# A change to a kernel

A Trainium2 kernel in Tile. Each change is traced through the code before it is run; then its result is given, and at the end why.

## The inputs

From the reference program:

~~~python
kernel_name = 'mk_decoder_postln_d1_seqx_r4_25ef60'
~~~

The reference program's inputs, by name, type and shape:

~~~text
x: float32 [32, 256, 256]
ctx_1024: float32 [32, 256, 256]
L0_attn_W_in: float32 [1024, 256]
L0_attn_b_in: float32 [1024]
L0_attn_conv_w: float32 [512, 1, 3]
L0_attn_conv_b: float32 [512]
L0_attn_W_x: float32 [96, 512]
L0_attn_W_dt: float32 [512, 64]
L0_attn_b_dt: float32 [512]
L0_attn_A_log: float32 [512, 16]
L0_attn_W_out: float32 [256, 512]
L0_attn_b_out: float32 [256]
L0_xattn_w_q: float32 [256, 256]
L0_xattn_b_q: float32 [256]
L0_xattn_w_k: float32 [256, 256]
L0_xattn_b_k: float32 [256]
L0_xattn_w_v: float32 [256, 256]
L0_xattn_b_v: float32 [256]
L0_xattn_w_o: float32 [256, 256]
L0_xattn_b_o: float32 [256]
L0_ffn_w1: float32 [8, 256, 704]
L0_ffn_w3: float32 [8, 256, 704]
L0_ffn_w2: float32 [8, 704, 256]
~~~

## The kernel

This version passes the check below. Lines that stand in the diff are not repeated here, as marked.

~~~python
from contextlib import ExitStack
import concourse.bass as bass
import concourse.tile as tile
from concourse import mybir
from concourse.masks import make_identity
from concourse._compat import with_exitstack
F32 = mybir.dt.float32
AF = mybir.ActivationFunctionType
ALU = mybir.AluOpType
AX = mybir.AxisListType
PSUM = bass.MemoryType.PSUM
DRAM = bass.MemoryType.DRAM
P = 128
B, L, D = 32, 256, 256
DI, NS, DTR = 512, 16, 64
NDC = DI // P
CHUNK = 64
NL = 8
DL = 16
NQ = NS // NL
GB = 2
STRIP = DL * GB
# ... lines 23 to 34 stand in the diff
    nc = tc.nc
    cpool = ctx.enter_context(tc.tile_pool(name="const", bufs=1))
    dram = ctx.enter_context(tc.tile_pool(name="dram", bufs=1, space=DRAM))
    ident = cpool.tile([P, P], F32, name="ident")
    make_identity(nc, ident)
    power = cpool.tile([P, 2, 1], F32, name="power")
    nc.gpsimd.memset(power, -0.5)
    x2d = dram.tile([B, L, D], F32, name="x2d")
    def layernorm(pool, tiles):
        n = len(tiles)
        mv = pool.tile([P, n, 2], F32, tag="ln_mv", name="ln_mv")
        for i, t in enumerate(tiles):
            st = pool.tile([P, 6], F32, tag="ln_st", name="ln_st")
# ... lines 48 to 59 stand in the diff
                t, t, AF.Identity, bias=off[:, i, :], scale=rstd[:, i, :]
            )
    with ExitStack() as ph:
        ph.enter_context(tc.manual_schedule())
        wp = ph.enter_context(tc.tile_pool(name="w", bufs=1))
        keep = ph.enter_context(tc.tile_pool(name="keep", bufs=1))
# ... lines 66 to 78 stand in the diff
            nc.sync.dma_start(xs[b], a["x"][b].rearrange("(t p) d -> p t d", p=P))
        def load_ctx(b):
            cts[b] = unit2.tile([P, 2, L], F32, tag="ctxT", name=f"ctxT_{b}")
            nc.sync.dma_start(cts[b], a["ctxT"][b].rearrange("(k p) t -> p k t", p=P))
        load_x(0)
        def weight(name, rows, cols):
            t = wp.tile([P, rows // P, cols], F32, name=name)
            nc.sync.dma_start(t, a[name].rearrange("(k p) c -> p k c", p=P))
            return t
        def column(name, cols):
            t = wp.tile([P, cols], F32, name=name)
            nc.sync.dma_start(t, a[name])
            return t
        def row(name):
            t = wp.tile([P, D], F32, name=name)
            nc.sync.dma_start(t, a[name].partition_broadcast(P))
            return t
        w_in = weight("w_in", D, 2 * DI)
        b_in = column("b_in", 2 * NDC)
        conv_w = column("conv_w", NDC * 3)
        conv_b = column("conv_b", NDC)
        w_x = weight("w_x", DI, DTR + 2 * NS)
        w_dt = wp.tile([DTR, DI], F32, name="w_dt")
        nc.sync.dma_start(w_dt, a["w_dt"])
        b_dt = column("b_dt", NDC)
        a_neg = wp.tile([P, NJ, GB, NDC * NQ], F32, name="a_neg")
        src = a["a_log"].rearrange("(j r g) (k n) -> j g k r n", r=DL, g=GB, n=NL)
        for k in range(NDC * NQ):
            for j in range(NJ):
                for g in range(GB):
                    nc.sync.dma_start(a_neg[:, j, g, k : k + 1], src[j, g, k].unsqueeze(2))
        nc.scalar.activation(a_neg, a_neg, AF.Exp)
        nc.vector.tensor_scalar_mul(a_neg, a_neg, -1.0)
        b_out = row("b_out")
        w_k = weight("w_k", D, NG * P)
        b_k = column("b_k", NG)
        w_v = weight("w_v", D, D)
        w_out = weight("w_out", DI, D)
        w_q = weight("w_q", D, NG * P)
# ... lines 118 to 124 stand in the diff
        taps = keep.tile([P, NDC * 3, P], F32, name="taps")
        for i in range(NDC * 3):
            nc.vector.tensor_scalar_mul(taps[:, i, :], ident, conv_w[:, i : i + 1])
        das = []
        for i in range(3):
            t = keep.tile([P, GB, NQ, L], F32, name=f"da_{i}")
            nc.gpsimd.memset(t, 0.0)
            das.append(t)
        sel_y = keep.tile([P, GB, STRIP], F32, name="sel_y")
        nc.gpsimd.memset(sel_y, 0.0)
        for g in range(GB):
            at = sel_y[:, g].rearrange("p (r g) -> p g r", g=GB)[:, g]
            nc.gpsimd.memset(at, 1.0)
            for base, sign in ((0, 1), (NL - 1, -1)):
                nc.gpsimd.affine_select(
                    out=at,
                    in_=at,
                    compare_op=ALU.is_ge,
                    fill=0.0,
                    base=base,
                    pattern=[[-sign * NL, DL]],
                    channel_multiplier=sign,
                )
        sel_b = keep.tile([DTR + NS, NQ, P], F32, name="sel_b")
        nc.gpsimd.memset(sel_b, 0.0)
        nc.gpsimd.affine_select(
            out=sel_b.rearrange("k q (r n) -> k q r n", n=NL),
            in_=sel_b.rearrange("k q (r n) -> k q r n", n=NL),
            compare_op=ALU.not_equal,
            fill=1.0,
            base=-DTR,
            pattern=[[-NL, NQ], [0, DL], [-1, NL]],
            channel_multiplier=1,
        )
        v = keep.tile([P, 2, H, 32], F32, name="v")
        nc.gpsimd.memset(v, 0.0)
# ... lines 161 to 166 stand in the diff
        nc.vector.tensor_copy(bv, b_v.to_broadcast([P, 2, P]))
        ps = bank("ps_bv")
        for k in range(2):
            nc.tensor.matmul(ps[:, :D], bv[:, k, :], w_o[:, k, :], start=(k == 0), stop=(k == 1))
        nc.vector.tensor_tensor(b_o, ps[:, :D], b_o, ALU.add)
        def transposes(src):
            ps = bank("ps_tr").rearrange("p (k t n) -> p k t n", k=2, t=2)
            for k in range(2):
                for t in range(2):
                    nc.tensor.transpose(ps[:, k, t, :], src[:, t, k * P : (k + 1) * P], ident)
            return ps.rearrange("p k t n -> p k (t n)")
        def product(name, lefts, rights, halves=2):
            ps = bank(name).rearrange("p (j n) -> p j n", j=2)
            for j in range(halves):
                terms = list(zip(lefts(j), rights(j)))
                for k, (l, r) in enumerate(terms):
                    nc.tensor.matmul(
                        ps[:, j, :], l, r, start=(k == 0), stop=(k == len(terms) - 1)
                    )
# ... lines 186 to 198 stand in the diff
                    "ps_in",
                    lambda j: [
                        w_in[:, k, (2 * m2 + j) * P : (2 * m2 + j + 1) * P] for k in range(2)
# ... lines 202 to 213 stand in the diff
            sress[b] = sres
            for c in range(NDC):
                m = NDC + c
# ... lines 217 to 222 stand in the diff
                    lambda j: [taps[:, 3 * (2 * c2 + j) + k, :] for k in range(3)],
                    lambda j: [xpad[:, 2 * c2 + j, k : k + L] for k in range(3)],
                )
# ... lines 226 to 238 stand in the diff
                nc.tensor.matmul(
                    ps[:R], w_x[:, k, :], u[:, k, :], start=(k == 0), stop=(k == NDC - 1)
                )
# ... lines 242 to 251 stand in the diff
                    lambda j: [w_dt[:, (2 * c2 + j) * P : (2 * c2 + j + 1) * P]],
                    lambda j: [xp[:DTR]],
                )
                for c2 in range(2)
# ... lines 256 to 278 stand in the diff
            nc.sync.dma_start(dds[b][1].rearrange("(c p) t -> p c t", p=P), u)
            load_c(b)
        loads, c_bcs, b_bcs, das_of, bus, hs = {}, {}, {}, {}, {}, {}
        def load_step(i):
            b, k = divmod(i, NBLK)
            t = ldp.tile([P, 2, GB, L], F32, tag="ld", name=f"ld_{b}_{k}")
            for s in range(2):
                src = dds[b][s, k * STRIP : (k + 1) * STRIP].rearrange("(r g) t -> r (g t)", g=GB)
                nc.sync.dma_start(
                    t[:, s].rearrange("p g t -> p (g t)"),
                    src.unsqueeze(1).to_broadcast([DL, NL, GB * L]),
                )
            loads[i] = t
        def load_c(b):
            t = unit2.tile([P, NQ, L], F32, tag="c_bc", name=f"c_bc_{b}")
            for q in range(NQ):
                src = bcds[b][q * NL : (q + 1) * NL]
                nc.sync.dma_start(t[:, q], src.unsqueeze(0).to_broadcast([DL, NL, L]))
            c_bcs[b] = t
        def spread_b(b):
            t = ps_bu.tile([P, NQ, L], F32, tag="b_bc", name=f"b_bc_{b}")
            xp = xps.pop(b)
            for q in range(NQ):
                nc.tensor.matmul(
                    t[:, q, :], sel_b[:, q, :], xp[: DTR + NS], start=True, stop=True
                )
            b_bcs[b] = t
        def decay(i):
            k = i % NBLK
            c, j = k // NJ, k % NJ
            da = das_of[i] = das[i % len(das)]
            for g in range(GB):
                for q in range(NQ):
                    nc.scalar.activation(
                        da[:, g, q].rearrange("p (k t) -> p k t", t=CHUNK)[:, :, 1:],
                        loads[i][:, 0, g].rearrange("p (k t) -> p k t", t=CHUNK)[:, :, 1:],
                        AF.Exp,
                        scale=a_neg[:, j, g, c * NQ + q : c * NQ + q + 1],
                    )
        def inject(i):
            bu = bus[i] = ps_bu.tile([P, GB, NQ, L], F32, tag="bu", name="bu")
            nc.vector.tensor_tensor(
                bu,
                loads.pop(i)[:, 1].unsqueeze(2).to_broadcast([P, GB, NQ, L]),
                b_bcs[i // NBLK].unsqueeze(1).to_broadcast([P, GB, NQ, L]),
                ALU.mult,
            )
        def recur(i):
            h = hs[i] = hp.tile([P, GB, NQ, L], F32, tag="h", name="h")
            nc.vector.tensor_tensor_scan(
                h.rearrange("p g q t -> p (g q t)"),
                das_of.pop(i).rearrange("p g q t -> p (g q t)"),
                bus.pop(i).rearrange("p g q t -> p (g q t)"),
                0.0,
                op0=ALU.mult,
                op1=ALU.add,
            )
        def weigh(i):
            c_bc = c_bcs[i // NBLK].unsqueeze(1).to_broadcast([P, GB, NQ, L])
            nc.gpsimd.tensor_tensor(hs[i], hs[i], c_bc, ALU.mult)
        def reduce(i):
            y = bank("y")[:, :L]
            for g in range(GB):
                for q in range(NQ):
                    for j in range(NJ):
                        nc.tensor.matmul(
                            y[32 * j : 32 * j + 32, :],
                            sel_y[:, g, :],
                            hs[i - NJ + 1 + j][:, g, q, :],
                            start=(g == 0 and q == 0),
                            stop=(g == GB - 1 and q == NQ - 1),
                            tile_position=(0, 32 * j),
                            skip_group_check=True,
                        )
            for j in range(NJ):
                del hs[i - j]
            return y
        def gate(i, y):
            b, c = i // NBLK, i % NBLK // NJ
            if c == 0:
                ygs[b] = unit1.tile([P, NDC, L], F32, tag="yg", name=f"yg_{b}")
            nc.vector.tensor_tensor(ygs[b][:, c, :], y, sress[b][:, c, :], ALU.mult)
# ... lines 361 to 366 stand in the diff
                lambda t: [w_out[:, k, :] for k in range(NDC)],
            )
            def project(w, src, g2):
                return product(
                    "ps_qk",
                    lambda j: [w[:, k, (2 * g2 + j) * P : (2 * g2 + j + 1) * P] for k in range(2)],
                    lambda j: [src[:, k, :] for k in range(2)],
                )
            def biased(dst, bias, pss):
                for g in range(NG):
                    nc.scalar.activation(
                        dst[:, g, :], pss[g // 2][:, g % 2], AF.Identity, bias=bias[:, g : g + 1]
                    )
            pss = [project(w_k, ctxT, g2) for g2 in range(2)]
# ... lines 381 to 411 stand in the diff
                for t in range(2):
                    for j in range(4):
                        r = 32 * j
                        nc.tensor.matmul(
                            ss[j][:, t, :],
                            left[r : r + 32, g, t * P : (t + 1) * P],
                            right[r : r + 32, g, :],
                            start=True,
                            stop=True,
# ... lines 421 to 431 stand in the diff
                for j in range(2):
                    for t in range(2):
                        nc.tensor.transpose(ps[:, j, t, :], mpad[:, t, 2 * g2 + j, :], ident)
                pss.append(ps)
            yield
            for g2, ps in enumerate(pss):
                q2 = qT[:, 2 * g2 : 2 * g2 + 2, :]
# ... lines 439 to 456 stand in the diff
                            stop=(k == 1),
# ... lines 458 to 473 stand in the diff
                nc.vector.reciprocal(rec, o[:, :, :, DK : DK + 1])
                nc.vector.tensor_tensor(
                    att[:, :, g2 * HH : (g2 + 1) * HH, :],
                    o[:, :, :, :DK],
# ... lines 478 to 547 stand in the diff
                load_ctx(b)
                spread_b(b)
            if i + AHEAD < STEPS:
                load_step(i + AHEAD)
            if i + 2 < STEPS:
                decay(i + 2)
# ... lines 554 to 675 stand in the diff
        p = np.zeros((H, 32) + w.shape[1:], w.dtype)
        p[:, :DK] = w.reshape((H, DK) + w.shape[1:])
        return p
    def columns(v):
        v = v.reshape(-1, P, int(np.prod(v.shape[1:], dtype=int)))
        return v.transpose(1, 0, 2).reshape(P, -1)
    b_k = heads(i["L0_xattn_b_k"])
    b_k[:, DK] = 1.0
    return {
        "x": i["x"],
        "ctxT": i["ctx_1024"].transpose(0, 2, 1),
        "w_in": i["L0_attn_W_in"].T,
        "b_in": columns(i["L0_attn_b_in"]),
        "conv_w": columns(i["L0_attn_conv_w"]),
        "conv_b": columns(i["L0_attn_conv_b"]),
        "w_x": i["L0_attn_W_x"].T,
        "w_dt": i["L0_attn_W_dt"].T,
        "b_dt": columns(i["L0_attn_b_dt"]),
        "a_log": columns(i["L0_attn_A_log"]),
        "w_out": i["L0_attn_W_out"].T,
        "b_out": i["L0_attn_b_out"],
        "w_q": heads(i["L0_xattn_w_q"]).reshape(NG * P, D).T,
        "b_q": columns(heads(i["L0_xattn_b_q"]).reshape(-1)),
        "w_k": heads(i["L0_xattn_w_k"]).reshape(NG * P, D).T,
        "b_k": columns(b_k.reshape(-1)),
        "w_v": i["L0_xattn_w_v"].T,
        "b_v": i["L0_xattn_b_v"],
        "w_o": i["L0_xattn_w_o"].T,
        "b_o": i["L0_xattn_b_o"],
        "w1": i["L0_ffn_w1"],
        "w3": i["L0_ffn_w3"],
        "w2": i["L0_ffn_w2"],
    }
def kernel(**inputs):
    import numpy as np
    import concourse.bacc as bacc
    from concourse.bass_utils import run_bass_kernel_spmd
    nc = bacc.Bacc("TRN2", target_bir_lowering=False, num_devices=1)
    arrays, aps = {}, {}
    for name, v in _laid_out({k: np.asarray(v) for k, v in inputs.items()}).items():
        v = np.ascontiguousarray(v)
        arrays[f"in_{name}"] = v
        aps[name] = nc.dram_tensor(
            f"in_{name}", v.shape, mybir.dt.from_np(v.dtype), kind="ExternalInput"
        ).ap()
    out = nc.dram_tensor("out", (B, L, D), F32, kind="ExternalOutput").ap()
    with tile.TileContext(nc) as tc:
        decoder_kernel(tc, aps, out)
    r = run_bass_kernel_spmd(nc, [arrays], core_ids=[0])
    return r.results[0]["out"]
~~~

## The check

Each version is built for the chip and then run in the instruction-level simulator with its race detector on. The run must end, and the outputs must be finite and agree with the reference within bounds. A version can fail by a data race, a semaphore race, a deadlock, NaN or inf, wrong values, a read of memory that it has not written, or a refusal by the build. The simulator fills memory that was never written with NaN and refuses most reads of bytes that still belong to an earlier tile. Tile gives a tile its slot at its first write; tiles of one tag take their slots in the order in which the code first writes them, while other ready work may be reordered; a deadlock over slots is found when the kernel is built.

## Change 1, to the kernel above

~~~diff
--- before.py
+++ after.py
@@ -23,12 +23,16 @@
 NBLK = DI // STRIP
 NJ = P // STRIP
 STEPS = B * NBLK
-AHEAD = 5
+AHEAD = 4
+RING = 5
 H, DK = 16, 16
 NG = 4
 E, FF = 8, 704
 NFC = 6
 CT = L // E
+GE = P // CT
+UNITS = B // GE * (E // 2)
+LAG = 6
 EPS = 1e-5
 @with_exitstack
 def decoder_kernel(ctx: ExitStack, tc: tile.TileContext, a: dict, out: bass.AP):
@@ -48,12 +52,14 @@
             nc.vector.bn_stats(st, t)
             nc.vector.bn_aggr(mv[:, i, :], st)
         yield
+        yield
         rstd = pool.tile([P, n, 1], F32, tag="ln_rstd", name="ln_rstd")
         nc.gpsimd.tensor_scalar_add(rstd, mv[:, :, 1:2], EPS)
         nc.gpsimd.tensor_tensor(rstd, rstd, power[:, :n, :], ALU.pow)
         off = pool.tile([P, n, 1], F32, tag="ln_off", name="ln_off")
         nc.gpsimd.tensor_tensor(off, mv[:, :, 0:1], rstd, ALU.mult)
         nc.gpsimd.tensor_scalar_mul(off, off, -1.0)
+        yield
         yield
         for i, t in enumerate(tiles):
             nc.scalar.activation(
@@ -66,13 +72,15 @@
         unit1 = ph.enter_context(tc.tile_pool(name="unit1", bufs=1))
         unit2 = ph.enter_context(tc.tile_pool(name="unit2", bufs=2))
         unit3 = ph.enter_context(tc.tile_pool(name="unit3", bufs=3))
-        esp = ph.enter_context(tc.tile_pool(name="esp", bufs=6))
+        esp = ph.enter_context(tc.tile_pool(name="esp", bufs=4))
+        halves = ph.enter_context(tc.tile_pool(name="halves", bufs=2))
+        fw = ph.enter_context(tc.tile_pool(name="fw", bufs=3))
         ldp = ph.enter_context(tc.tile_pool(name="ldp", bufs=AHEAD + 1))
-        hp = ph.enter_context(tc.tile_pool(name="hp", bufs=7))
+        hp = ph.enter_context(tc.tile_pool(name="hp", bufs=6))
         small = ph.enter_context(tc.tile_pool(name="small", bufs=4))
         bcd = ph.enter_context(tc.tile_pool(name="bcd", bufs=2, space=DRAM))
         ps_bu = ph.enter_context(tc.tile_pool(name="ps_bu", bufs=1, space=PSUM))
-        ps_mm = ph.enter_context(tc.tile_pool(name="ps_mm", bufs=5, space=PSUM))
+        ps_mm = ph.enter_context(tc.tile_pool(name="ps_mm", bufs=RING, space=PSUM))
         xs, cts = {}, {}
         def load_x(b):
             xs[b] = unit3.tile([P, 2, D], F32, tag="x", name=f"x_{b}")
@@ -118,7 +126,7 @@
         b_q = column("b_q", NG)
         w_o = weight("w_o", D, D)
         b_o = row("b_o")
-        b_v = column_v = wp.tile([P, 2, 1], F32, name="b_v")
+        b_v = wp.tile([P, 2, 1], F32, name="b_v")
         nc.sync.dma_start(b_v, a["b_v"].rearrange("(k p o) -> p k o", p=P, o=1))
         xpad = keep.tile([P, NDC, L + 2], F32, name="xpad")
         nc.gpsimd.memset(xpad[:, :, :2], 0.0)
@@ -161,6 +169,15 @@
         nc.gpsimd.memset(v[:, :, :, DK : DK + 1], 1.0)
         mpad = keep.tile([P, 2, NG, P], F32, name="mpad")
         nc.gpsimd.memset(mpad, 0.0)
+        live = 0
+        def take(n):
+            nonlocal live
+            while live + n > RING:
+                yield
+            live += n
+        def done(n):
+            nonlocal live
+            live -= n
         def bank(name):
             return ps_mm.tile([P, 2 * L], F32, tag="mm", name=name)
         bv = unit1.tile([P, 2, P], F32, tag="xT", name="bv")
@@ -186,13 +203,12 @@
             return ps
         xps, dds, sress, bcds, ygs = {}, {}, {}, {}, {}
         def pre(b):
+            yield from take(1)
             ps = transposes(xs[b])
             yield
             xT = unit1.tile([P, 2, L], F32, tag="xT", name=f"xT_{b}")
             nc.scalar.copy(xT, ps)
-            nc.gpsimd.tensor_tensor(
-                xs[b], xs[b], b_out.unsqueeze(1).to_broadcast([P, 2, D]), ALU.add
-            )
+            done(1)
             yield
             def project(m2):
                 return product(
@@ -202,12 +218,18 @@
                     ],
                     lambda j: [xT[:, k, :] for k in range(2)],
                 )
+            yield from take(2)
             pss = [project(m2) for m2 in range(2)]
             yield
+            nc.gpsimd.tensor_tensor(
+                xs[b], xs[b], b_out.unsqueeze(1).to_broadcast([P, 2, D]), ALU.add
+            )
             for c in range(NDC):
                 nc.scalar.activation(
                     xpad[:, c, 2:], pss[c // 2][:, c % 2], AF.Identity, bias=b_in[:, c : c + 1]
                 )
+            done(2)
+            yield from take(2)
             pss = [project(m2) for m2 in range(2, 4)]
             yield
             sres = unit2.tile([P, NDC, L], F32, tag="sres", name=f"sres_{b}")
@@ -217,6 +239,8 @@
                 nc.scalar.activation(
                     sres[:, c, :], pss[c // 2][:, c % 2], AF.Identity, bias=b_in[:, m : m + 1]
                 )
+            done(2)
+            yield from take(2)
             pss = [
                 product(
                     "ps_conv",
@@ -226,13 +250,16 @@
                 for c2 in range(2)
             ]
             yield
+            expert_step(True)
             nc.scalar.activation(sres, sres, AF.Silu)
             u = unit1.tile([P, NDC, L], F32, tag="u", name=f"u_{b}")
             for c in range(NDC):
                 nc.scalar.activation(
                     u[:, c, :], pss[c // 2][:, c % 2], AF.Silu, bias=conv_b[:, c : c + 1]
                 )
-            yield
+            done(2)
+            yield
+            yield from take(1)
             ps = bank("ps_x")[:, :L]
             R = DTR + 2 * NS
             for k in range(NDC):
@@ -242,10 +269,12 @@
             yield
             xp = unit2.tile([P, L], F32, tag="xp", name=f"xp_{b}")
             nc.scalar.copy(xp[:R], ps[:R])
+            done(1)
             xps[b] = xp
             bcds[b] = bcd.tile([NS, L], F32, tag="bcd", name=f"bcd_{b}")
             nc.sync.dma_start(bcds[b], xp[DTR + NS : R])
             yield
+            yield from take(2)
             pss = [
                 product(
                     "ps_dt",
@@ -256,23 +285,28 @@
             ]
             yield
             z = unit1.tile([P, NDC, L], F32, tag="delta", name=f"delta_{b}")
-            e = unit1.tile([P, NDC, L], F32, tag="e", name=f"ez_{b}")
-            for dst, f in ((e, AF.Abs), (z, AF.Relu)):
-                for c in range(NDC):
+            es = [halves.tile([P, 2, L], F32, tag="e", name=f"ez_{b}") for _ in range(2)]
+            for c in range(NDC):
+                for dst, f in ((es[c // 2][:, c % 2, :], AF.Abs), (z[:, c, :], AF.Relu)):
                     nc.scalar.activation(
-                        dst[:, c, :], pss[c // 2][:, c % 2], f, bias=b_dt[:, c : c + 1]
+                        dst, pss[c // 2][:, c % 2], f, bias=b_dt[:, c : c + 1]
                     )
-            yield
-            nc.scalar.activation(e, e, AF.Exp, scale=-1.0)
-            lw = unit1.tile([P, NDC, L], F32, tag="lw", name=f"lw_{b}")
-            nc.scalar.activation(lw, e, AF.Ln, bias=1.0)
-            yield
-            nc.gpsimd.tensor_tensor(z, z, lw, ALU.add)
-            nc.gpsimd.tensor_scalar(lw, e, 1.0, -1.0, op0=ALU.add, op1=ALU.add)
-            yield
-            nc.gpsimd.tensor_tensor(e, e, lw, ALU.subtract)
-            nc.gpsimd.tensor_tensor(z, z, e, ALU.add)
-            yield
+            done(2)
+            yield
+            for e in es:
+                nc.scalar.activation(e, e, AF.Exp, scale=-1.0)
+            lws = [halves.tile([P, 2, L], F32, tag="lw", name=f"lw_{b}") for _ in range(2)]
+            for e, lw in zip(es, lws):
+                nc.scalar.activation(lw, e, AF.Ln, bias=1.0)
+            yield
+            yield
+            for c2, (e, lw) in enumerate(zip(es, lws)):
+                z2 = z[:, 2 * c2 : 2 * c2 + 2, :]
+                nc.gpsimd.tensor_tensor(z2, z2, lw, ALU.add)
+                nc.gpsimd.tensor_scalar(lw, e, 1.0, -1.0, op0=ALU.add, op1=ALU.add)
+                nc.gpsimd.tensor_tensor(e, e, lw, ALU.subtract)
+                nc.gpsimd.tensor_tensor(z2, z2, e, ALU.add)
+                yield
             dds[b] = bcd.tile([2, DI, L], F32, tag="dd", name=f"dd_{b}")
             nc.sync.dma_start(dds[b][0].rearrange("(c p) t -> p c t", p=P), z)
             nc.gpsimd.tensor_tensor(u, z, u, ALU.mult)
@@ -361,6 +395,7 @@
         def attn(b):
             yg = ygs.pop(b)
             ctxT = cts.pop(b)
+            yield from take(3)
             ps_out = product(
                 "ps_out",
                 lambda t: [yg[:, k, t * P : (t + 1) * P] for k in range(NDC)],
@@ -381,31 +416,44 @@
             yield
             x1 = unit1.tile([P, 2, D], F32, tag="x1", name=f"x1_{b}")
             nc.vector.tensor_tensor(x1, ps_out, xs.pop(b), ALU.add)
+            done(1)
             norm = layernorm(small, [x1[:, t, :] for t in range(2)])
             next(norm)
             kT = unit1.tile([P, NG, L], F32, tag="kT", name=f"kT_{b}")
             biased(kT, b_k, pss)
+            done(2)
             yield
             next(norm)
+            yield
+            next(norm)
+            yield
+            next(norm)
+            yield
+            next(norm, None)
+            yield from take(1)
             ps = product(
                 "ps_v",
                 lambda t: [ctxT[:, k, t * P : (t + 1) * P] for k in range(2)],
                 lambda t: [w_v[:, k, :] for k in range(2)],
             )
             yield
-            next(norm, None)
             nc.scalar.copy(v[:, :, :, :DK], ps.rearrange("p t (h d) -> p t h d", d=DK))
-            yield
+            done(1)
+            yield from take(1)
             ps = transposes(x1)
             yield
             x1T = unit1.tile([P, 2, L], F32, tag="x1T", name=f"x1T_{b}")
             nc.scalar.copy(x1T, ps)
-            nc.gpsimd.tensor_tensor(x1, x1, b_o.unsqueeze(1).to_broadcast([P, 2, D]), ALU.add)
-            yield
+            done(1)
+            yield
+            yield from take(2)
             pss = [project(w_q, x1T, g2) for g2 in range(2)]
             yield
             qT = unit1.tile([P, NG, L], F32, tag="qT", name=f"qT_{b}")
             biased(qT, b_q, pss)
+            done(2)
+            nc.gpsimd.tensor_tensor(x1, x1, b_o.unsqueeze(1).to_broadcast([P, 2, D]), ALU.add)
+            yield
             yield
             def scores(g, left, right):
                 ss = [bank("s").rearrange("p (t n) -> p t n", t=2) for _ in range(4)]
@@ -421,11 +469,14 @@
                         )
                 return ss
             for g in range(NG):
+                yield from take(4)
                 ss = scores(g, qT, kT)
                 yield
                 for j, s in enumerate(ss):
                     nc.vector.tensor_reduce(mpad[:, :, g, 32 * j + DK], s, AX.X, ALU.max)
-            yield
+                done(4)
+                yield
+            yield from take(2)
             pss = []
             for g2 in range(2):
                 ps = bank("ps_m").rearrange("p (j t n) -> p j t n", j=2, t=2)
@@ -439,18 +490,16 @@
                 nc.vector.tensor_tensor(
                     q2, q2, ps.rearrange("p j t n -> p j (t n)"), ALU.subtract
                 )
+            done(2)
             yield
             att = unit1.tile([P, 2, H, DK], F32, tag="att", name=f"att_{b}")
             HH = H // 2
-            oT = None
             def attend(g, ess):
-                nonlocal oT
-                if g % 2 == 0:
-                    oT = bank("ps_oT").rearrange("p (g n) -> p g n", g=2)
+                oT = bank("ps_oT")[:, :L]
                 for k in range(2):
                     for j in range(4):
                         nc.tensor.matmul(
-                            oT[32 * j : 32 * j + 32, g % 2, :],
+                            oT[32 * j : 32 * j + 32, :],
                             v[:, k, 4 * g + j, :],
                             ess[j][:, k, :],
                             start=(k == 0),
@@ -458,16 +507,16 @@
                             tile_position=(0, 32 * j),
                             skip_group_check=True,
                         )
-            def divide(g2, oT):
-                oS = unit1.tile([P, 2, L], F32, tag="oS", name="oS")
-                nc.scalar.copy(oS, oT)
-                yield
+                return oT
+            def divide(g2, oS):
+                yield from take(1)
                 ps = bank("ps_oB").rearrange("p (t j n) -> p t j n", t=2, j=2)
                 for t in range(2):
                     for j in range(2):
                         nc.tensor.transpose(
                             ps[:, t, j, :], oS[:, j, t * P : (t + 1) * P], ident
                         )
+                yield
                 yield
                 o = ps.rearrange("p t g (j c) -> p t (g j) c", c=32)
                 rec = small.tile([P, 2, HH, 1], F32, tag="rec", name="rec")
@@ -478,70 +527,213 @@
                     rec.to_broadcast([P, 2, HH, DK]),
                     ALU.mult,
                 )
-            last, div = None, iter(())
+                done(1)
+            last, oS = None, None
             for g in range(NG + 1):
+                yield from take((4 if g < NG else 0) + (1 if g else 0))
                 if g < NG:
                     ss = scores(g, kT, qT)
-                yield
-                next(div, None)
+                if g:
+                    oT = attend(g - 1, last)
+                yield
                 ess = []
                 if g < NG:
                     for s in ss:
                         es = esp.tile([P, 2, L], F32, tag="es", name="es")
                         nc.scalar.activation(es, s, AF.Exp, scale=1.0 / DK**0.5)
                         ess.append(es)
+                    done(4)
                 if last is not None:
-                    attend(g - 1, last)
-                    if g == 2:
-                        div = divide(0, oT)
+                    if g % 2:
+                        oS = unit1.tile([P, 2, L], F32, tag="x1T", name="oS")
+                    nc.scalar.copy(oS[:, (g - 1) % 2, :], oT)
+                    done(1)
                 last = ess
                 yield
-                next(div, None)
-            for _ in div:
-                pass
-            for _ in divide(1, oT):
-                yield
-            yield
+                if g and g % 2 == 0:
+                    yield from divide(g // 2 - 1, oS)
+                    yield
+            yield
+            yield from take(1)
             ps = transposes(att.rearrange("p t h d -> p t (h d)"))
             yield
-            aT = unit1.tile([P, 2, L], F32, tag="aT", name=f"aT_{b}")
+            aT = unit1.tile([P, 2, L], F32, tag="x1T", name=f"aT_{b}")
             nc.scalar.copy(aT, ps)
-            yield
+            done(1)
+            yield
+            yield from take(1)
             ps = product(
                 "ps_o",
                 lambda t: [aT[:, k, t * P : (t + 1) * P] for k in range(2)],
                 lambda t: [w_o[:, k, :] for k in range(2)],
             )
             yield
-            x2 = unit1.tile([P, 2, D], F32, tag="x2", name=f"x2_{b}")
-            nc.vector.tensor_tensor(x2, ps, x1, ALU.add)
-            for _ in layernorm(small, [x2[:, t, :] for t in range(2)]):
-                yield
-            yield
-            nc.sync.dma_start(x2d[b].rearrange("(t p) d -> p t d", p=P), x2)
+            yield
+            nc.vector.tensor_tensor(x1, ps, x1, ALU.add)
+            done(1)
+            for _ in layernorm(small, [x1[:, t, :] for t in range(2)]):
+                yield
+            yield
+            nc.sync.dma_start(x2d[b].rearrange("(t p) d -> p t d", p=P), x1)
+        FS = [(e, f) for e in range(2) for f in range(NFC - 1)] + [(e, NFC - 1) for e in range(2)]
+        FULL = len(FS) - 2
+        REST = FF - (NFC - 1) * P
+        w13s, w2s, xes = {}, {}, {}
+        def load_w13(u, which, e):
+            t = fw.tile([P, 2, FF], F32, tag="w13", name=f"{which}_{u}_{e}")
+            src = a[which][2 * (u % 4) + e].rearrange("(k p) f -> p k f", p=P)
+            nc.sync.dma_start(t, src)
+            w13s[u, which, e] = t
+        def load_w2(u, e):
+            t = unit1.tile([P, NFC, D], F32, tag="w2", name=f"w2_{u}_{e}")
+            src = a["w2"][2 * (u % 4) + e]
+            full = (NFC - 1) * P
+            nc.sync.dma_start(t[:, : NFC - 1, :], src[:full].rearrange("(k p) d -> p k d", p=P))
+            nc.sync.dma_start(t[:REST, NFC - 1, :], src[full:])
+            w2s[u, e] = t
+        def rows_of(t, u, e):
+            g, ee = u // 4, 2 * (u % 4) + e
+            return t[GE * g : GE * (g + 1), CT * ee : CT * (ee + 1), :]
+        def load_xe(u):
+            xes[u] = unit1.tile([P, 2, D], F32, tag="xe", name=f"xe_{u}")
+            for e in range(2):
+                nc.sync.dma_start(xes[u][:, e, :], rows_of(x2d, u, e))
+        def expert_loads(u):
+            load_xe(u)
+            load_w2(u, 0)
+        HOLD = object()
+        def expert_unit(u):
+            xe = xes.pop(u)
+            yield from take(1)
+            ps = bank("ps_xe").rearrange("p (k e n) -> p k e n", k=2, e=2)
+            for k in range(2):
+                for e in range(2):
+                    nc.tensor.transpose(ps[:, k, e, :], xe[:, e, k * P : (k + 1) * P], ident)
+            yield
+            x2T = unit1.tile([P, 2, 2, P], F32, tag="x2T", name=f"x2T_{u}")
+            nc.scalar.copy(x2T, ps)
+            done(1)
+            yield
+            def hidden(which, b):
+                ps = bank("ps_h").rearrange("p (i n) -> p i n", i=4)
+                for i in range(4):
+                    e, f = FS[4 * b + i]
+                    m = min(P, FF - f * P)
+                    for k in range(2):
+                        nc.tensor.matmul(
+                            ps[:m, i, :],
+                            w13s[u, which, e][:, k, f * P : f * P + m],
+                            x2T[:, k, e, :],
+                            start=(k == 0),
+                            stop=(k == 1),
+                        )
+                return ps
+            def parts(b):
+                if 4 * b + 4 <= FULL:
+                    return [(P, 0, 4)]
+                return [(P, 0, 2), (REST, 2, 4)]
+            h = unit1.tile([P, len(FS), P], F32, tag="h_ff", name=f"h_{u}")
+            for b in range(3):
+                yield from take(1)
+                ps = hidden("w1", b)
+                yield
+                for m, i, j in parts(b):
+                    nc.scalar.copy(h[:m, 4 * b + i : 4 * b + j, :], ps[:m, i:j, :])
+                done(1)
+                yield
+            load_w13(u, "w3", 1)
+            yield HOLD
+            nc.scalar.activation(h[:, :FULL, :], h[:, :FULL, :], AF.Silu)
+            nc.scalar.activation(h[:REST, FULL:, :], h[:REST, FULL:, :], AF.Silu)
+            yield
+            for b in range(3):
+                yield from take(1)
+                ps = hidden("w3", b)
+                yield
+                yield
+                for m, i, j in parts(b):
+                    at_ = h[:m, 4 * b + i : 4 * b + j, :]
+                    nc.vector.tensor_tensor(at_, at_, ps[:m, i:j, :], ALU.mult)
+                done(1)
+                if b == 1 and u + 1 < UNITS:
+                    load_w13(u + 1, "w1", 0)
+            yield from take(1)
+            po = bank("ps_down").rearrange("p (e n) -> p e n", e=2)
+            for e in range(2):
+                terms = [i for i in range(len(FS)) if FS[i][0] == e]
+                for i in terms:
+                    f = FS[i][1]
+                    m = min(P, FF - f * P)
+                    nc.tensor.matmul(
+                        po[:, e, :],
+                        h[:m, i, :],
+                        w2s[u, e][:m, f, :],
+                        start=(i == terms[0]),
+                        stop=(i == terms[-1]),
+                    )
+                yield
+                if e == 0:
+                    load_w2(u, 1)
+                    if u + 1 < UNITS:
+                        load_w13(u + 1, "w1", 1)
+                    yield
+            nc.vector.tensor_tensor(xe, po, xe, ALU.add)
+            done(1)
+            for _ in layernorm(small, [xe[:, e, :] for e in range(2)]):
+                yield
+            yield
+            for e in range(2):
+                nc.sync.dma_start(rows_of(out, u, e), xe[:, e, :])
+            if u + 1 < UNITS:
+                load_w13(u + 1, "w3", 0)
+                if (u + 1) % 4:
+                    expert_loads(u + 1)
+        unit, held = iter(()), False
+        def expert_step(on_hold=False):
+            nonlocal held
+            if held == on_hold:
+                held = next(unit, None) is HOLD
         def run(gen, n=1):
             for _ in range(n):
                 if next(gen, gen) is gen:
                     return
-        later = {}
-        def at(i, f):
-            later.setdefault(i, []).append(f)
+        def drain(gen):
+            tries = 0
+            for _ in gen:
+                tries += 1
+                assert tries < 1000, (live, i, [getattr(c, 'gi_frame', None) and c.gi_frame.f_lineno for c in (nxt, prev, sums, unit)])
+                for o in (nxt, prev, sums):
+                    if o is not gen:
+                        run(o)
+                if unit is not gen:
+                    expert_step()
         def summed(i):
+            for _ in range(2):
+                yield
+            yield from take(1)
             y = reduce(i)
-            at(i + 3, lambda: gate(i, y))
+            yield
+            gate(i, y)
+            done(1)
         for _ in pre(0):
             pass
         for i in range(AHEAD):
             load_step(i)
         for i in range(2):
             decay(i)
-        nxt, prev = iter(()), iter(())
-        for i in range(STEPS + 4):
+        nxt, prev, sums = iter(()), iter(()), iter(())
+        for i in range(STEPS + 6):
             b, k = divmod(i, NBLK)
+            if k == 0:
+                drain(nxt)
+                nxt = iter(())
             if k == 0 and b < B:
-                for _ in nxt:
-                    pass
-                nxt = iter(())
+                u = b - LAG
+                if u >= 0:
+                    if u % 4 == 0:
+                        expert_loads(u)
+                    drain(unit)
+                    unit = expert_unit(u)
                 if b + 1 < B:
                     load_x(b + 1)
                     nxt = pre(b + 1)
@@ -554,122 +746,37 @@
             if i < STEPS:
                 inject(i)
             run(prev)
+            expert_step()
             if i < STEPS:
                 recur(i)
             run(nxt)
             run(prev)
             if i < STEPS:
                 weigh(i)
-            for f in later.pop(i, ()):
-                f()
+            run(sums)
             if i % NJ == NJ - 1 and i < STEPS:
-                at(i + 2, lambda i=i: summed(i))
-            run(prev if k % 2 else nxt)
-            if k == 3 and b:
-                for _ in prev:
-                    pass
+                drain(sums)
+                sums = summed(i)
+            if b == LAG - 1 and k == NBLK - 1:
+                for which, e in (("w1", 0), ("w1", 1), ("w3", 0)):
+                    load_w13(0, which, e)
+            expert_step()
+            run(prev)
+            if k % 2 == 0:
+                run(nxt)
+            if b + 1 == B and k == NBLK // 2:
+                expert_step(True)
+            if k == 5 and b:
+                drain(prev)
                 prev = attn(b - 1)
-        for _ in prev:
-            pass
-    with ExitStack() as ph:
-        f1 = ph.enter_context(tc.tile_pool(name="f1", bufs=2))
-        fh = ph.enter_context(tc.tile_pool(name="fh", bufs=2))
-        fe = ph.enter_context(tc.tile_pool(name="fe", bufs=4))
-        small = ph.enter_context(tc.tile_pool(name="fsmall", bufs=4))
-        ps_g = ph.enter_context(tc.tile_pool(name="ps_g", bufs=2, space=PSUM))
-        ps_o = ph.enter_context(tc.tile_pool(name="ps_o", bufs=2, space=PSUM))
-        ps_t = ph.enter_context(tc.tile_pool(name="ps_t", bufs=2, space=PSUM))
-        G = B // 4
-        TH = 512
-        loaded = {}
-        def load(e):
-            w1 = f1.tile([P, 2, FF], F32, tag="w1", name=f"w1_{e}")
-            nc.sync.dma_start(w1, a["w1"][e].rearrange("(k p) f -> p k f", p=P))
-            w3 = f1.tile([P, 2, FF], F32, tag="w3", name=f"w3_{e}")
-            nc.sync.dma_start(w3, a["w3"][e].rearrange("(k p) f -> p k f", p=P))
-            w2 = f1.tile([P, NFC, D], F32, tag="w2", name=f"w2_{e}")
-            full = (NFC - 1) * P
-            nc.sync.dma_start(
-                w2[:, : NFC - 1, :], a["w2"][e, :full].rearrange("(k p) d -> p k d", p=P)
-            )
-            nc.sync.dma_start(w2[: FF - full, NFC - 1, :], a["w2"][e, full:])
-            xe = f1.tile([P, G, D], F32, tag="xe", name=f"xe_{e}")
-            src = x2d.rearrange("(g j) t d -> j t g d", j=4)
-            for j in range(4):
-                nc.sync.dma_start(
-                    xe[CT * j : CT * (j + 1)], src[j, CT * e : CT * (e + 1)]
-                )
-            loaded[e] = (w1, w3, w2, xe)
-        def up(e, half, x2T):
-            w1, w3, w2, xe = loaded[e]
-            h = fh.tile([P, NFC, TH], F32, tag="h", name="h_ff")
-            cols = slice(half * TH, (half + 1) * TH)
-            for f in range(NFC):
-                m = min(P, FF - f * P)
-                pg = ps_g.tile([P, TH], F32, tag="pg", name="pg")
-                pu = ps_g.tile([P, TH], F32, tag="pu", name="pu")
-                for w, ps in ((w1, pg), (w3, pu)):
-                    for k in range(2):
-                        nc.tensor.matmul(
-                            ps[:m],
-                            w[:, k, f * P : f * P + m],
-                            x2T[:, k, cols],
-                            start=(k == 0),
-                            stop=(k == 1),
-                        )
-                sg = fe.tile([P, TH], F32, tag="sg", name="sg")
-                nc.scalar.activation(sg[:m], pg[:m], AF.Silu)
-                nc.vector.tensor_tensor(h[:m, f, :], sg[:m], pu[:m], ALU.mult)
-            return h
-        def down(e, half, h):
-            w1, w3, w2, xe = loaded[e]
-            for g2 in range(2):
-                ps = ps_o.tile([P, 2, D], F32, tag="po", name="po")
-                for j in range(2):
-                    t = 2 * g2 + j
-                    for f in range(NFC):
-                        m = min(P, FF - f * P)
-                        nc.tensor.matmul(
-                            ps[:, j, :],
-                            h[:m, f, t * P : (t + 1) * P],
-                            w2[:m, f, :],
-                            start=(f == 0),
-                            stop=(f == NFC - 1),
-                        )
-                g = 4 * half + 2 * g2
-                xo = fe.tile([P, 2, D], F32, tag="xo", name="xo")
-                nc.vector.tensor_tensor(xo, ps, xe[:, g : g + 2, :], ALU.add)
-                for _ in layernorm(small, [xo[:, j, :] for j in range(2)]):
-                    pass
-                dst = out.rearrange("(g j) t d -> j t g d", j=4)
-                for j in range(4):
-                    nc.sync.dma_start(
-                        dst[j, CT * e : CT * (e + 1), g : g + 2, :], xo[CT * j : CT * (j + 1)]
-                    )
-        load(0)
-        pending = None
-        for e in range(E):
-            xe = loaded[e][3]
-            x2T = f1.tile([P, 2, G * P], F32, tag="x2T", name=f"x2T_{e}")
-            for g2 in range(G // 2):
-                ps = ps_t.tile([P, 2, 2, P], F32, tag="pt", name="pt")
-                for k in range(2):
-                    for j in range(2):
-                        nc.tensor.transpose(
-                            ps[:, k, j, :], xe[:, 2 * g2 + j, k * P : (k + 1) * P], ident
-                        )
-                nc.scalar.copy(
-                    x2T[:, :, 2 * g2 * P : (2 * g2 + 2) * P],
-                    ps.rearrange("p k j n -> p k (j n)"),
-                )
-            for half in range(2):
-                h = up(e, half, x2T)
-                if pending is not None:
-                    down(*pending)
-                pending = (e, half, h)
-                if half == 0 and e + 1 < E:
-                    load(e + 1)
-        down(*pending)
+        drain(unit)
+        for u in range(B - LAG, UNITS):
+            if u == UNITS - 4:
+                drain(prev)
+            if u % 4 == 0:
+                expert_loads(u)
+            unit = expert_unit(u)
+            drain(unit)
 def _laid_out(i):
     import numpy as np
     def heads(w):
~~~

### Trace

1. Hunks in order.
- Constants: AHEAD 4, RING 5, GE 4, UNITS 32, LAG 6.
- `layernorm`: four yields instead of two.
- Pools: esp 4, new `halves` (2) and `fw` (3), ldp 5, hp 6, `ps_mm` RING.
- `b_v`: alias dropped.
- `take`/`done`: a Python count of live `mm` banks.
- `pre`: takes added, `expert_step(True)` before Silu, e/lw split into halves.
- `attn`: takes, one-bank `oT`, `oS`/`aT` on tag `x1T`, x2 folded into x1.
- New `expert_unit` with tags `w13`, `w2`, `xe`, `x2T`, `h_ff`, replacing the second phase.
- Main loop: drains, two `expert_step()` per trip, `sums`, tail over units 26 to 31.

2. SBUF, bytes per partition. const 544; w 30720; keep 32032; unit1 45056; unit2 18432; unit3 6144; esp 8192; halves 8192; fw 16896; ldp 20480; hp 24576; small about 768. The sum is 212032. The Trainium skill's SBUF page gives about 208 KiB usable. It fits by about 800 on the printed tags. PSUM: bu 2 banks, b_bc 1, mm 5, total 8.

3. Operands. GpSimd handles only SBUF tiles (z, lw, e, xs, x1 among them); PSUM reads are on ScalarE and VectorE, as the PSUM page requires. `nc.vector.tensor_tensor(xe, po, xe, ALU.add)` has one PSUM input. Legal.

4. Expert shapes. `FS` has 12 entries, FULL = 10, REST = 704 - 640 = 64. `parts(2)` gives (128, 0..2) and (64, 2..4), so `h[:64, 10:12]` is written and read with m = 64. `w2` row block 5 is written for 64 partitions and read for 64. Nothing unwritten is read.

5. `w13`, three slots: w1_0, w1_1, w3_0 first. w3_1 follows all w1 reads of slot 0; the next w1_0 is loaded after b == 1, when w1_1 is finished; the next w1_1 and w3_0 follow the last w3 product. The rotation is consistent.

6. x2d readiness: unit 4g starts at b = 4g + 6; attn(4g + 3) is created at b = 4g + 4 and drained at b = 4g + 5, k = 5. The tail drains prev before unit 28. All rows are written before they are loaded.

7. Suspicion: tags `xe` and `w2` have one slot, and for u % 4 == 0 the loop runs `expert_loads(u)` before `drain(unit)`. Is unit u - 1 always exhausted by then? NBLK = 16, so a batch offers 32 `expert_step()` calls. The unit needs resume 9 to reach `yield HOLD` (r1, r2 for the transpose and copy; r3 to r8 for three w1 groups), and r25 to end. Past HOLD only `expert_step(True)` advances it, because `if held == on_hold` is false for the ordinary call.

8. When does `pre` call `expert_step(True)`? On its sixth resume: transposes r1, copy r2, project r3, r4, conv r5, then r6. One trip's order is prev, expert, nxt, prev, sums, expert, prev, and nxt again on even k.

9. Where is attn at k = 0 of b = 6? Its 48 resumes at three per trip start at k = 6 of b = 5. With takes counted (r1 takes 3; r12, r14, r16, r18 take 4; r24, r26 take 5; sums is delayed once at k = 14) it keeps pace, so r31 falls on the first call of k = 0 and takes all 5 banks.

10. b = 6 by hand, live counts:
- k = 0: prev r31, live 5. Expert and nxt block. Prev r32, live 0. Expert r1, prev r33, nxt r1: live 3.
- k = 1: prev r34, expert r2, nxt r2: live 0. Prev r35, expert r3, live 2.
- k = 2: prev r37, expert r4, nxt r3, sums, expert r5, prev r39 (live 5), nxt r4 (frees 2, takes 2).
- k = 3: prev r40, expert r6, nxt r5, expert r7.
- k = 4: prev r43, expert r8, then nxt r6 calls `expert_step(True)`.

At that call the unit has done r8, and held is False, so the call does nothing. Without the first block nxt r6 would fall at k = 3 with the unit at r7, which misses too.

11. The second `expert_step()` of k = 4 makes r9: held becomes True. The rest of the batch has no `expert_step(True)`; the explicit one needs `b + 1 == B`. Unit 0 therefore stands at HOLD until b = 7, k = 0, where `drain(unit)` iterates the generator directly and finishes it. For u = 1 no early load precedes the drain, so this trip is harmless.

12. Does held recover? `drain(unit)` never resets it: `for _ in gen` bypasses `expert_step`, so held stays True. In b = 7 every `expert_step()` is void until pre's r6, whose `expert_step(True)` now makes unit 1's r1 and clears held. About eight further steps reach HOLD near k = 8, again with no later release. Batches 8 and 9 repeat this for units 2 and 3.

13. b = 10, u = 4: `if u % 4 == 0: expert_loads(u)` runs while unit 3 stands at HOLD. `load_xe(4)` writes the one `xe` slot, whose holder xe_3 still has its add, layernorm and output DMA to come in the code. `load_w2(4, 0)` writes the one `w2` slot before w2_3_0 has any read. The drain then traces unit 3's rest, including `load_w2(u, 1)`.

14. The cycle: w2_3_1 is first written after w2_4_0, so its slot needs the reads of w2_4_0, which belong to unit 4. Unit 4's matmuls are traced after unit 3's matmuls, and those need w2_3_1. Likewise the load of xe_4 waits for the output DMA of xe_3, issued later on the same sync queue. Neither order can be met, and slots are settled at build.

15. Remaining places. `oS` then `aT` on tag `x1T` are written after x1T's last projection read and after the transposes of the older oS: ordered. The `take` counts match the bank allocations and stay at most 5.

16. Weighing: the SBUF sum is tight but fits, and the other places close. The one-slot loads ahead of an unfinished unit 3 follow from deterministic Python counts, on every schedule. The forecast is a slot deadlock at the build; a stale-tile refusal would be the lesser alternative.

Verdict before the run: it deadlocks (chance of passing: 10 in 100).

### Result

The version deadlocked.

~~~text
DeadlockException: Deadlock detected!
Tile xe_4_7286 (needed by I-7287, InstDMACopy from kernel.py::600) is waiting for a slot of tag 'xe' of pool 'unit1' (bufs=1); all of that tag's slots are held by xe_3_6642.
If the tiles on a line above must be live at the same time, raise bufs= for their tag or give some of them another tag.
  line 829, in kernel: with tile.TileContext(nc) as tc:
~~~

## Trying a fix

Steps 13 and 14 found it: `xe_4_7286`, written by I-7287, wants the single `xe` slot while `xe_3_6642` still has its add, layernorm and output DMA to come in `drain(unit)`. The drain must precede `expert_loads(u)`; `w2` is mended by the same swap.

~~~diff
--- before.py
+++ after.py
@@ -731,7 +731,7 @@
                 u = b - LAG
                 if u >= 0:
+                    drain(unit)
                     if u % 4 == 0:
                         expert_loads(u)
-                    drain(unit)
                     unit = expert_unit(u)
                 if b + 1 < B:
~~~

Unit u - 1 is traced to its end before the loads of u = 4, 8, ..., 24, so both one-slot tags have had their last accesses. The tail already drains unit 27 before unit 28 loads. Neither the generator counts nor the space changes. The remaining risk is a hidden fault: `hp` has 6 slots, yet `recur(i + 3)` can precede `reduce(i)` with seven h tiles. The message lists no h tile, so that weighs little. Chance of passing: 82 in 100.

The patched version passed the check.

The pass confirms that draining first removes the deadlock; that swap was the single hunk, but no run tested the `w2` wait apart from `xe`. The patched version was not run on a chip. The patch cures the fault: the load of `xe_4` now stands behind the output DMA of `xe_3` on the sync queue. A `held` left True by `drain(unit)` remains a place to tidy. Six `hp` slots sufficed: the write in `recur(i + 3)` waits for `reduce(i)`, which is traced later but does not wait for that write.

## Why change 1 failed

A tile's first write waits for the last use of the tile that holds its slot, so no such use may be ordered behind that write. Here `xe` has `bufs=1`, and the output DMA of `xe_3` came after the load of `xe_4` on the sync queue.

Before the change, the feed-forward phase had two slots in `f1`, and `load(e + 1)` came after `down(*pending)`, the last user of expert e - 1. The change took the second slot away from `xe` and `w2` and, at units 4, 8, ..., 24, that order too.

On a chip. The build stops while the instructions are being ordered, so no program exists and nothing reaches a chip.

The trace in hindsight. The forecast was right, by the true cause. Step 13 decided it, on the counts of steps 7 to 12: HOLD at the ninth resume, unit 0's missed release at k = 4 of batch 6 and, for units 1 to 3, the release that step 12 shows spent on the first resume. The space total of step 2 and the eight PSUM banks hold when recounted.

Step 7's "only `expert_step(True)` advances it" is too strong: `drain(unit)` advances the unit too, as step 11 says.

The result settles that the slot of xe_3 was not released when xe_4 needed it. Step 14 puts the `w2` cycle first; the message names `xe` alone, so `w2` is a second wait that follows from the same line order. No run shows it alone, and the patched version removes it by the same move.

To carry over. When the main loop loads a unit's tile, find the earlier tile whose slot it takes (with one slot, the tile just before) and check that no use of that tile is ordered behind the load, on its queue or through a dependence. Exhausting the old generator first ensures that here. To see whether it is exhausted, count its resumes, including any hold that ordinary steps cannot pass.
